# A change to a kernel

A Trainium2 kernel in raw Bass. Each change is traced through the code before it is run; then its result is given, and at the end why.

## The inputs

From the reference program:

~~~python
kernel_name = 'mk_prb_d1_jaxref_r4_0c0792'
~~~

The reference program's inputs, by name, type and shape:

~~~text
L0_attn_x: float32 [8, 512, 256]
L0_attn_Wq: float32 [256, 1024]
L0_attn_Wk: float32 [256, 256]
L0_attn_Wv: float32 [256, 256]
L0_attn_Wo: float32 [1024, 256]
L0_ffn_w_router: float32 [256]
L0_ffn_W1: float32 [256, 1024]
L0_ffn_b1: float32 [1024]
L0_ffn_W2: float32 [1024, 256]
L0_ffn_b2: float32 [256]
~~~

## The kernel

This version passes the check below. Parts that the changes do not touch are left out, as marked.

~~~python
from contextlib import ExitStack
import numpy as np
import concourse.mybir as mybir
F32 = mybir.dt.float32
F32R = mybir.dt.float32r
BF16 = mybir.dt.bfloat16
ALU = mybir.AluOpType
ACT = mybir.ActivationFunctionType
AX = mybir.AxisListType
P = 128
B, L, D = 8, 512, 256
H, KV, HD = 16, 4, 64
HALF = HD // 2
G = H // KV
F = 1024
TT = L // P
DK = D // P
FC = F // P
SEL = L // 2
RT = SEL // P
STEPS = B * KV
EPS = 1e-5
ROW_SLOPE, ROW_MAX, ROWS = HD, HD + 2, HD + 4
BIAS_LO = 32
def past(b, n):
    return not isinstance(b, int) or b >= n
class Kept:
    def __init__(self, nc, ctx):
        def sb(name, shape, dt=F32):
            return ctx.enter_context(nc.sbuf_tensor("kept_" + name, shape, dt))
        self.ident = sb("ident", [P, P])
        self.cos, self.sin = sb("cos", [P, L]), sb("sin", [P, L])
# ... lines 33 to 53 left out
def project(pe, bank, wh, wl, xT, head, done):
    columns = slice(head * HD, (head + 2) * HD)
    i = 0
    for w, part in ((wh, 0), (wl, 0), (wh, 1)):
        for k in range(DK):
            last = pe.matmul(bank[:], w[:, k, columns], xT[:, part, k], start=(i == 0), stop=(i == 3 * DK - 1))
# ... lines 60 to 67 left out
def phase_one(nc, dram, ctx, kept):
    def sb(name, shape, dt=F32):
        return ctx.enter_context(nc.sbuf_tensor(name, shape, dt))
    def ps(name):
        return ctx.enter_context(nc.psum_tensor(name, [P, 512], F32))
    def sem(name):
        return ctx.enter_context(nc.semaphore(name))
    W1h, W1l = sb("W1h", [P, DK, F], F32R), sb("W1l", [P, DK, F], F32R)
    W2h, W2l = sb("W2h", [P, FC, D], F32R), sb("W2l", [P, FC, D], F32R)
    stage = kept.work[:].rearrange("p (a n) -> p a n", a=2)
    ident, iota, iotac = kept.ident, sb("iota", [P, SEL]), sb("iotac", [P, RT])
# ... lines 79 to 110 left out
    w_hi, w_lo, mem_set, pick_set = sem("w_hi"), sem("w_lo"), sem("mem_set"), sem("pick_set")
# ... lines 112 to 124 left out
    def pipeline(eng, step, after=None):
# ... lines 126 to 159 left out
        for at in (0, BIAS_LO):
# ... lines 161 to 198 left out
    def _(pool):
# ... lines 200 to 204 left out
        for at in (0, BIAS_LO):
# ... lines 206 to 216 left out
        def step(n, f, b, par):
# ... lines 218 to 233 left out
            if n is None and f is None:
# ... lines 235 to 238 left out
                for i in range(2):
                    pool.wait_ge(kept.q_hi, i + 1)
                    pool.tensor_tensor(kept.qs[:, 0, 2 + i], kept.straight[:, i], kept.qs[:, 0, i].bitcast(F32),
                                       ALU.subtract).then_inc(kept.q_lo, 1)
# ... lines 243 to 248 left out
    def _(act):
        def step(n, f, b, par):
            if f is not None:
                for k in range(DK):
# ... lines 253 to 255 left out
                    act.activation(xTh[:, par, k], bank_xt[k][:], ACT.Copy).then_inc(xth_done, 1)
            if b is not None:
                for part, dst in enumerate((xsh, xsl)):
# ... lines 259 to 261 left out
                    act.activation(dst[:], bank_sel[part][:], ACT.Copy).then_inc(sel_done, 1)
            if f is not None:
# ... lines 264 to 266 left out
                act.activation(th[:, par], score[:, par], ACT.Tanh, scale=0.5).then_inc(th_done, 1)
# ... lines 268 to 270 left out
                act.activation(xh[:, par], xn[:, par], ACT.Copy).then_inc(xh_done, 1)
            if b is not None:
                for c2 in range(FC // 2 + 1):
# ... lines 274 to 280 left out
                    if c2 > 0:
# ... lines 282 to 284 left out
                        act.activation(gh[:, 2 * c2 - 2:2 * c2], g[:, 2 * c2 - 2:2 * c2], ACT.Copy).then_inc(gh_done, 1)
# ... lines 286 to 292 left out
            if n is None and f is None:
                for i in range(2):
                    act.wait_ge(kept.k_sum, i + 1)
                    act.activation(kept.ks[:, i], kept.ks[:, 2 + i].bitcast(F32), ACT.Copy).then_inc(kept.k_hi, 1)
                for i in range(2):
                    act.wait_ge(kept.q_sum, i + 1)
                    act.activation(kept.qs[:, 0, i], kept.straight[:, i], ACT.Copy).then_inc(kept.q_hi, 1)
            if b is not None:
                for r in range(RT):
# ... lines 302 to 304 left out
                    act.activation(yh[:, r], bank_y[r][:, 0:D], ACT.Copy).then_inc(yh_done, 1)
        def weights(i):
            if i == 1:
                for n, w in enumerate((W1h, W2h)):
                    act.wait_ge(w_in[n], 16)
                    act.activation(flat(w), stage[:, n], ACT.Copy).then_inc(w_hi, 1)
                act.wait_ge(late_in, LATE)
                act.wait_ge(mem_set, 3)
                act.activation(biasrows[0:1], bias2[0:1], ACT.Copy).then_inc(bias_hi, 1)
                act.activation(bias2h[BIAS_LO:BIAS_LO + 1].bitcast(F32R), bias2[BIAS_LO:BIAS_LO + 1],
                               ACT.Copy).then_inc(bias_hi, 1)
            if i == 2:
                act.wait_ge(attn_in, 3 * 16)
                for hi, _, at, size, scale, _ in ATTENTION:
                    act.activation(flat(hi), staged(at, size), ACT.Copy, scale=scale).then_inc(attn_hi, 1)
        pipeline(act, step, weights)
    @block.vector
    def _(dve):
        def statistics(n, slot):
            dve.wait_ge(x_in[slot], 8 * (n - slot) + 16)
            for t in range(TT):
                dve.bn_stats(stats[:, slot, t], x[:, slot, t]).then_inc(bn_done, 1)
            dve.wait_ge(bn_done, TT * (n + 1))
            even, odd = stats[:, slot, :, 1:3], stats[:, slot, :, 4:6]
            dve.tensor_tensor(both[:, 0], even, odd, ALU.add).then_inc(ag_done, 1)
            dve.tensor_tensor(both[:, 1], even, odd, ALU.subtract).then_inc(ag_done, 1)
            dve.wait_ge(ag_done, 5 * n + 2)
            dve.tensor_scalar(mean[:, slot], both[:, 0, :, 0], 0.5, None, ALU.mult).then_inc(ag_done, 1)
            dve.tensor_scalar(both[:, 2, :, 0], both[:, 0, :, 1], 1.0 / D, EPS, ALU.mult, ALU.add).then_inc(ag_done, 1)
            dve.scalar_tensor_tensor(out=both[:, 2, :, 1], in0=both[:, 1, :, 0], scalar=0.25, in1=both[:, 1, :, 0],
                                     op0=ALU.mult, op1=ALU.mult).then_inc(ag_done, 1)
            dve.wait_ge(ag_done, 5 * (n + 1))
            dve.tensor_tensor(vare[:, slot], both[:, 2, :, 0], both[:, 2, :, 1], ALU.add).then_inc(vare_done, 1)
        def normalize(n, slot):
            dve.wait_ge(rstd_done, n + 1)
            if past(n, 2):
                dve.wait_ge(xl_done, n - 1)
                dve.wait_ge(res_done, n - 1)
                dve.wait_ge(xt_mm, DK * (n - 1))
                dve.wait_ge(score_done, TT * (n - 1))
            for t in range(TT):
                dve.tensor_scalar(xn[:, slot, t], x[:, slot, t], mean[:, slot, t:t + 1], rstd[:, slot, t:t + 1],
                                  ALU.subtract, ALU.mult).then_inc(xn_done, 1)
        def weight_lo(n, lo, hi):
            dve.wait_ge(w_hi, n + 1)
            dve.tensor_tensor(flat(lo), stage[:, n], flat(hi).bitcast(F32), ALU.subtract).then_inc(w_lo, 1)
        def compare(f, par, tiles):
            for t in tiles:
                for part in range(2):
# ... lines 354 to 356 left out
                    own = score[:, par, t:t + 1]
# ... lines 358 to 366 left out
        def turn_first():
# ... lines 368 to 370 left out
            for i in range(2):
                dve.wait_ge(kept.k_mm, i + 1)
                dve.tensor_tensor(ks[:, 2 + i].bitcast(F32), bank_xt[i][:], kept.cos[:], ALU.mult).then_inc(kept.k_mul, 1)
                dve.tensor_tensor(ks[:, i].bitcast(F32), bank_xt[i][:], kept.sin[:], ALU.mult).then_inc(kept.k_mul, 1)
            dve.wait_ge(res_done, B)
            for i in range(2):
                dve.wait_ge(kept.q_mm, i + 1)
                dve.tensor_tensor(straight[:, i], bank_q[i][:], kept.cos[:], ALU.mult).then_inc(kept.q_mul, 1)
                dve.tensor_tensor(qs[:, 0, 2 + i].bitcast(F32), bank_q[i][:], kept.sin[:],
                                  ALU.mult).then_inc(kept.q_mul, 1)
            dve.wait_ge(kept.kswap_in, 16 * 4)
            for i in range(2):
                heads = ks[:, 2 + i].bitcast(F32)
                dve.tensor_tensor(heads, heads, kswapped[:, i], ALU.subtract).then_inc(kept.k_sum, 1)
            dve.wait_ge(kept.swap_in, 16 * 4)
            for i in range(2):
                dve.wait_ge(kept.q_mul, 4)
                dve.tensor_tensor(straight[:, i], straight[:, i], kept.swapped[:, i],
                                  ALU.subtract).then_inc(kept.q_sum, 1)
        def step(n, f, b, par):
# ... lines 391 to 393 left out
            if f is not None:
                for k in range(DK):
                    dve.wait_ge(xth_done, DK * f + k + 1)
                    dve.tensor_tensor(xTl[:, par, k], bank_xt[k][:], xTh[:, par, k].bitcast(F32),
                                      ALU.subtract).then_inc(xtl_done, 1)
            if n is not None and not second:
                statistics(n, 1 - par)
            if f is not None:
                dve.wait_ge(srow_mm, f + 1)
                if isinstance(f, int) and f == 0:
# ... lines 404 to 409 left out
            if f is not None:
# ... lines 411 to 413 left out
                for t in range(TT):
                    dve.tensor_scalar(Gm[:, par, t], iota[:], rk[:, par, 0, t:t + 1], rk[:, par, 1, t:t + 1],
                                      ALU.subtract, ALU.is_equal).then_inc(g_done, 1)
# ... lines 417 to 419 left out
                dve.tensor_scalar(wt[:, par], th[:, par], 0.5, 0.5, ALU.mult, ALU.add).then_inc(wt_done, 1)
            if n is not None:
                normalize(n, 1 - par)
            if b is not None:
                for r in range(RT):
                    dve.wait_ge(yh_done, RT * b + r + 1)
                    dve.tensor_tensor(yl[:, r], bank_y[r][:, 0:D], yh[:, r].bitcast(F32),
                                      ALU.subtract).then_inc(yl_done, 1)
# ... lines 428 to 434 left out
            if n is not None:
                dve.wait_ge(xn_done, TT * (n + 1))
                if isinstance(n, int) and n == 0:
                    dve.wait_ge(c_in, CONSTANTS)
                for t in range(TT):
                    dve.tensor_tensor_reduce(out=prod[:, t], in0=xn[:, 1 - par, t], in1=router[:], scale=1.0, scalar=0.0,
                                             op0=ALU.mult, op1=ALU.add,
# ... lines 442 to 444 left out
            if b is not None:
                back = 1 - par
# ... lines 447 to 450 left out
                for t in range(TT):
                    dve.wait_ge(scat_mm, TT * b + 2 * (t // 2) + 2)
                    dve.scalar_tensor_tensor(out=rs[:, t], in0=bank_back[t // 2][:, (t % 2) * D:(t % 2 + 1) * D],
                                             scalar=wt[:, back, t:t + 1], in1=res[:, back, t],
                                             op0=ALU.mult, op1=ALU.add).then_inc(rs_done, 1)
        def weights(i):
            if i == 0:
                dve.wait_ge(mem_set, 2)
            if i == 1:
# ... lines 460 to 462 left out
                dve.tensor_tensor(biasrows[lo], bias2[lo], bias2h[lo], ALU.subtract).then_inc(bias_lo, 1)
            if i == 2:
                for n, (hi, lo, at, size, scale, _) in enumerate(ATTENTION):
                    dve.wait_ge(attn_hi, n + 1)
                    dve.scalar_tensor_tensor(out=flat(lo), in0=staged(at, size), scalar=scale,
                                             in1=flat(hi).bitcast(F32), op0=ALU.mult,
                                             op1=ALU.subtract).then_inc(attn_lo, 1)
# ... lines 470 to 472 left out
    def _(pe):
        def step(n, f, b, par):
            back = 1 - par
            def rank_row():
                pe.wait_ge(rank_done, TT * (f + 1))
                for t in range(TT):
                    last = pe.transpose(bank_row[:, t * P:(t + 1) * P],
                                        rank[:, par, t:t + 1].to_broadcast([P, P]), ident[:])
                last.then_inc(rrow_mm, 1)
            def select(part, src):
                for k in range(DK):
                    for t in range(TT):
                        last = pe.matmul(bank_sel[part][:, k * SEL:(k + 1) * SEL],
                                         src[:, par, t, k * P:(k + 1) * P], Gm[:, par, t],
                                         start=(t == 0), stop=(t == TT - 1))
                last.then_inc(sel_mm, 1)
            if f is not None:
# ... lines 490 to 492 left out
                for t in range(TT):
                    last = pe.transpose(bank_row[:, t * P:(t + 1) * P],
                                        score[:, par, t:t + 1].to_broadcast([P, P]), ident[:])
                last.then_inc(srow_mm, 1)
            if b is not None:
                if isinstance(b, int) and b == 0:
                    pe.wait_ge(w_lo, 1)
                if n is None and f is None:
                    pe.wait_ge(kept.xt_in, 16)
                    pe.wait_ge(attn_lo, 3)
                    pe.wait_ge(xth_done, DK * B)
                    pe.wait_ge(xtl_done, DK * B)
# ... lines 505 to 507 left out
                if n is None and f is None:
                    pe.wait_ge(gt_done, RT * B)
# ... lines 510 to 514 left out
                for c2 in range(FC // 2):
                    if past(b, 1) or c2 >= 2:
                        pe.wait_ge(gelu_done, FC * b + 2 * (c2 - 1))
                    for c in (2 * c2, 2 * c2 + 1):
                        out = bank_h[c2 % 2][:, (c % 2) * SEL:(c % 2 + 1) * SEL]
                        i = 0
                        for w, xs in ((W1h, xsh), (W1l, xsh), (W1h, xsl)):
                            if c == 0 and i == 2 * DK:
                                pe.wait_ge(sel_done, 2 * (b + 1))
                            for k in range(DK):
                                last = pe.matmul(out, w[:, k, c * P:(c + 1) * P], xs[:, k * SEL:(k + 1) * SEL],
                                                 start=(i == 0), stop=(i == 3 * DK - 1))
                                i += 1
                    last.then_inc(h_mm, 1)
                if isinstance(b, int) and b == 0:
                    pe.wait_ge(w_lo, 2)
# ... lines 531 to 542 left out
                for r in range(RT):
                    for c in range(FC):
                        if r == 0 and c % 2 == 0:
                            pe.wait_ge(gl_done, FC // 2 * b + c // 2 + 1)
                        last = pe.matmul(bank_y[r][:, 0:D], gl[:, c, r * P:(r + 1) * P], W2h[:, c],
                                         start=False, stop=(c == FC - 1))
                    last.then_inc(y_mm, 1)
# ... lines 550 to 563 left out
            if n is not None:
                if isinstance(n, int) and n == 0:
# ... lines 566 to 569 left out
                for k in range(DK):
                    for t in range(TT):
                        last = pe.transpose(bank_xt[k][:, t * P:(t + 1) * P], xn[:, 1 - par, t, k * P:(k + 1) * P], ident[:])
                    last.then_inc(xt_mm, 1)
            if b is not None:
                pe.wait_ge(yl_done, RT * (b + 1))
                pe.wait_ge(gt_done, RT * (b + 1))
                for t in range(TT):
                    i = 0
                    for r in range(RT):
                        for part in (yh, yl):
                            last = pe.matmul(bank_back[t // 2][:, (t % 2) * D:(t % 2 + 1) * D],
                                             GT[:, back, r, t * P:(t + 1) * P], part[:, r],
                                             start=(i == 0), stop=(i == 2 * RT - 1))
                            i += 1
                    last.then_inc(scat_mm, 1)
# ... lines 586 to 589 left out
def phase_two(nc, dram, ctx, kept):
    def sb(name, shape, dt=F32):
        return ctx.enter_context(nc.sbuf_tensor("a_" + name, shape, dt))
    def ps(name, shape):
        return ctx.enter_context(nc.psum_tensor("a_" + name, shape, F32))
    def sem(name):
        return ctx.enter_context(nc.semaphore("a_" + name))
    PAIRS = H // 2
# ... lines 598 to 606 stand in the diff
    k1, k2 = sb("k1", [P, KV, L], F32R), sb("k2", [P, KV, L], F32R)
# ... lines 608 to 618 stand in the diff
    bank_f = [ps("bank_f0", [P, L]), ps("bank_f1", [P, L])]
    last_bank = (bank_m[:, 0], bank_m[:, 1], bank_s[:, 0], bank_s[:, 1])
    FIRST = (bank_m, bank_s)
    w_in, w_hi, w_lo = sem("w_in"), sem("w_hi"), sem("w_lo")
    key_rows = sem("key_rows")
    rows_set, late_rows, mem_set = sem("rows_set"), sem("late_rows"), sem("mem_set")
    slopes, keyrows = kept.slopes, kept.swapped[:, 0]
    def slope_columns(g):
        return (slopes[ROW_SLOPE:ROW_MAX, g * G:(g + 1) * G].rearrange("p (h o) -> p h o", o=1)
                .to_broadcast([ROW_MAX - ROW_SLOPE, G, L]))
    acc_in = sem("acc_in")
    q_mm, q_mul, swap_in, q_sum, q_hi, q_lo = kept.q_mm, kept.q_mul, kept.swap_in, kept.q_sum, kept.q_hi, kept.q_lo
    k_mm, k_mul, kswap_in, k_sum, k_hi, k_lo = kept.k_mm, kept.k_mul, kept.kswap_in, kept.k_sum, kept.k_hi, kept.k_lo
    v_mm, v_done, wo_mm = sem("v_mm"), sem("v_done"), sem("wo_mm")
    q1_in = [[sem(f"q1_in{g}_{n}") for n in range(2)] for g in range(KV)]
    k1_in, k2_in, v_in = ([sem(f"{n}{g}") for g in range(KV)] for n in ("k1_in", "k2_in", "v_in"))
    q2_in, max_in = [sem(f"q2_in{n}") for n in range(2)], sem("max_in")
    max_mm, max_done, maxT_mm, neg_hi, neg_lo = (
        sem("max_mm"), sem("max_done"), sem("maxT_mm"), sem("neg_hi"), sem("neg_lo"))
    score_mm, exp_done, pv_mm, psum_done, den_mm = (
# ... lines 639 to 644 stand in the diff
    def is_last(b):
        return isinstance(b, int) and b == B - 1
    def batches(eng, body):
        body(0)
        with eng.Fori(1, B - 1) as b:
            body(b)
        body(B - 1)
    def max_unit(b, g, u):
        ahead = g + (1 if u < AHEAD else 2)
        if is_last(b) and ahead >= KV:
            return None
        return b + ahead // KV, ahead % KV, (u + UNITS - AHEAD) % UNITS
    def projects(b, g):
        return not (is_last(b) and g >= 1)
    def rotates(b, g):
        return not (is_last(b) and g >= 2)
    HELD = ((2, 3, 6, 7), (1, 2, 4, 5), (2, 3, 6, 7), (1, 2, 5))
    def holds_values(b, g, u):
        if u not in HELD[g]:
            return False
# ... lines 665 to 675 stand in the diff
        def load_acc(b):
            sp.dma_start(acc[:], dram["res"][b].rearrange("(t p) d -> p t d", p=P)).then_inc(acc_in, 16)
        def store_out(b):
            sp.wait_ge(acc_done, 2 * TT * (b + 1))
            sp.dma_start(dram["out"][b].rearrange("(t p) d -> p t d", p=P), acc[:]).then_inc(out_done, 16)
# ... lines 681 to 689 left out
        def place_q1(f, g, n):
# ... lines 691 to 693 left out
            for j in range(2):
                sp.dma_start(q1[0:HD, g, 2 * n + j].bitcast(F32),
                             qs[j * HD:(j + 1) * HD, f % 2, n].bitcast(F32)).then_inc(q1_in[g][n], 16)
        def place_k1(f, b, g):
# ... lines 698 to 701 left out
            sp.dma_start(k1[0:HD, g].bitcast(F32), ks[j * HD:(j + 1) * HD, n].bitcast(F32)).then_inc(k1_in[g], 16)
        def place_k2(f, b, g):
# ... lines 704 to 707 left out
            for part, src in ((1, n), (0, 2 + n)):
                sp.dma_start(k2[part * HD:(part + 1) * HD, g].bitcast(F32),
                             ks[j * HD:(j + 1) * HD, src].bitcast(F32)).then_inc(k2_in[g], 16)
        def place_v(f, b, g):
# ... lines 712 to 714 left out
            sp.dma_start(v[:, g], vs[:, :, g * HD:(g + 1) * HD]).then_inc(v_in[g], 16)
        def place_q2(b, g):
            f, slot = 4 * b + g, g % 2
# ... lines 718 to 720 left out
            heads = q2[:, slot].rearrange("p (n j) l -> p n j l", j=2)
            for part in range(2):
                for j in range(2):
                    sp.dma_start(heads[part * HD:(part + 1) * HD, :, j].bitcast(F32),
                                 qs[j * HD:(j + 1) * HD, slot, 2 * part:2 * part + 2].bitcast(F32)).then_inc(q2_in[slot], 16)
        def place_max(f, g):
            for row, src, ready in ((ROW_MAX, nmh, neg_hi), (ROW_MAX + 1, nml, neg_lo)):
                sp.wait_ge(ready, f + 1)
                sp.dma_start(q1[row:row + 1, g].rearrange("o h (t c) -> o (h t) c", c=P).bitcast(F32),
                             src[0:G * TT, :].bitcast(F32)).then_inc(max_in, 16)
# ... lines 731 to 746 left out
        sp.wait_ge(kept.rs_out, 16 * B)
        load_acc(0)
        def body(b):
            for g in range(KV):
                s = 4 * b + g
                if not (is_last(b) and g == KV - 1):
# ... lines 753 to 760 left out
                if g == 3 and not is_last(b):
# ... lines 762 to 767 left out
                if g == 2 and not is_last(b):
# ... lines 769 to 771 left out
                if g == 2 and not is_last(b):
                    place_k2(s + 2, b + 1, 0)
                if g == 0 and not is_last(b):
                    sp.wait_ge(q_mm, 2 * (s + 4))
                    load_xt(sp, dram, kept, b + 1)
                if g == 1 and not is_last(b):
                    swap_keys(b + 1)
                if not (is_last(b) and g == KV - 1):
# ... lines 780 to 782 left out
                if g == KV - 1 and not is_last(b):
                    place_v(s + 1, b + 1, 0)
                    place_v(s + 2, b + 1, 1)
        for b in range(B):
            body(b)
        store_out(B - 1)
        sp.wait_ge(out_done, 16 * B)
    @block.gpsimd
    def _(pool):
        pool.memset(mx[:], 0.0).then_inc(mem_set, 1)
        pool.memset(ones[:], 1.0).then_inc(mem_set, 1)
        def lo_queries(f, slot, n):
            pool.wait_ge(q_hi, 2 * f + n + 1)
            pool.tensor_tensor(qs[:, slot, 2 + n], straight[:, n], qs[:, slot, n].bitcast(F32),
                               ALU.subtract).then_inc(q_lo, 1)
        def lo_keys(b, n):
# ... lines 799 to 818 stand in the diff
            lo_queries(1, 1, n)
        def body(b):
            for g in range(KV):
# ... lines 822 to 833 stand in the diff
                        lo_queries(s + 2, g % 2, 1)
# ... lines 835 to 842 stand in the diff
        act.preload_act_table_set("natural_log_exp_and_others")
        def keys_hi(b, n):
            act.wait_ge(k_sum, 2 * b + n + 1)
            act.activation(ks[:, n], ks[:, 2 + n].bitcast(F32), ACT.Copy).then_inc(k_hi, 1)
        def queries_hi(f, b, g, n):
            slot = g % 2
            if past(f, 2):
                placed, last = (b, g - 2) if g >= 2 else (b - 1, g + 2)
                act.wait_ge(q1_in[last][n], Q1_IN * (placed + 1))
            act.wait_ge(q_sum, 2 * f + n + 1)
            act.activation(qs[:, slot, n], straight[:, n], ACT.Copy).then_inc(q_hi, 1)
        def values(b, half, bank=None):
            act.wait_ge(v_mm, 2 * b + half + 1)
            act.wait_ge(k_sum, 2 * (b + 1))
            if past(b, 1):
                for g in range(KV):
                    act.wait_ge(v_in[g], V_IN * b)
# ... lines 860 to 886 stand in the diff
        for half in range(2):
            values(0, half, (bank_o, bank_d)[half])
        act.wait_ge(w_in, 16)
        act.activation(flat(Woh), stage, ACT.Copy).then_inc(w_hi, 1)
        for n in range(2):
            queries_hi(1, 0, 1, n)
        act.wait_ge(kept.slopes_in, 16)
        for g in (2, 3):
            act.activation(q1[ROW_SLOPE:ROW_MAX, g], slope_columns(g), ACT.Copy).then_inc(late_rows, 1)
        def body(b):
            for g in range(KV):
                s = 4 * b + g
                before = (b, g - 1) if g else (b - 1, KV - 1)
                for u in range(UNITS):
                    n, kt, r = UNITS * s + u, u % TT, 2 * s + u // TT
                    act.wait_ge(score_mm, n + 1)
                    if past(b, 1) or n >= TT:
                        act.wait_ge(pv_mm, n - TT + 1)
# ... lines 905 to 936 stand in the diff
        dve.wait_ge(kept.keyrows_in, 16)
        dve.tensor_copy(k1[ROW_SLOPE:ROWS, 0], keyrows[ROW_SLOPE:ROWS, :]).then_inc(rows_set, 1)
        for g in range(2):
            dve.tensor_copy(q1[ROW_SLOPE:ROW_MAX, g], slope_columns(g)).then_inc(rows_set, 1)
        def turn_queries(f, b, g, n):
            slot = g % 2
# ... lines 943 to 947 left out
            dve.tensor_tensor(straight[:, n], bank_f[n][:], cos[:], ALU.mult).then_inc(q_mul, 1)
            if past(f, 2):
                placed, last = (b, g - 2) if g >= 2 else (b - 1, g + 2)
                dve.wait_ge(q2_in[slot], Q2_IN * (2 * placed + last // 2 + 1))
            dve.tensor_tensor(qs[:, slot, 2 + n].bitcast(F32), bank_f[n][:], sin[:], ALU.mult).then_inc(q_mul, 1)
        def sum_queries(f, n):
            dve.wait_ge(swap_in, SWAP_IN * (f + 1))
            dve.wait_ge(q_mul, 4 * (f + 1))
            dve.tensor_tensor(straight[:, n], straight[:, n], swapped[:, n], ALU.subtract).then_inc(q_sum, 1)
        def turn_keys(b, n):
# ... lines 958 to 962 left out
            dve.tensor_tensor(ks[:, 2 + n].bitcast(F32), bank_f[n][:], cos[:], ALU.mult).then_inc(k_mul, 1)
            dve.tensor_tensor(ks[:, n].bitcast(F32), bank_f[n][:], sin[:], ALU.mult).then_inc(k_mul, 1)
        def sum_keys(b, n):
            dve.wait_ge(kswap_in, SWAP_IN * (b + 1))
            heads = ks[:, 2 + n].bitcast(F32)
            dve.tensor_tensor(heads, heads, kswapped[:, n], ALU.subtract).then_inc(k_sum, 1)
        def maxima(b, g, i, bank=bank_m):
            f, parity = 4 * b + g, g % 2
# ... lines 971 to 997 stand in the diff
            dve.wait_ge(wo_mm, n + 1)
            if half == 0:
                dve.wait_ge(acc_in, 16 * (b + 1))
            else:
                dve.wait_ge(acc_done, n - TT + 1)
            dve.tensor_tensor(acc[:, t], bank[:, 0:D], acc[:, t], ALU.add).then_inc(acc_done, 1)
# ... lines 1004 to 1016 left out
        def body(b):
# ... lines 1018 to 1022 left out
            for g in range(KV):
                s = 4 * b + g
                for u in range(UNITS):
                    if u == 5 and not (is_last(b) and g == KV - 1):
                        negate(s + 1)
                    if (m := max_unit(b, g, u)):
                        maxima(*m)
                    if g % 2 == 1 and u < 3:
                        add_part(g, u + 1)
# ... lines 1032 to 1052 stand in the diff
    def _(pe):
        def after_query(f, n):
            pe.wait_ge(q_mul, 4 * f + 2 * n + 2)
        def after_key(b, n):
            pe.wait_ge(k_mul, 4 * b + 2 * n + 2)
        def after_values(b, n):
# ... lines 1059 to 1061 left out
        def queries(g, n):
            project(pe, bank_f[n], Wqh, Wql, xT, G * g + 2 * n, q_mm)
        def keys(n):
            project(pe, bank_f[n], Wkh, Wkl, xT, 2 * n, k_mm)
        def values(half, bank=None):
            bank = bank_f[half] if bank is None else bank
            for t in (2 * half, 2 * half + 1):
                i = 0
                for part, w in ((0, Wvh), (1, Wvh), (0, Wvl)):
                    for k in range(DK):
                        last = pe.matmul(bank[:, (t % 2) * KV * HD:(t % 2 + 1) * KV * HD],
# ... lines 1073 to 1075 left out
            last.then_inc(v_mm, 1)
        def output(b, half, t):
            pe.wait_ge(ol_done, PAIRS * b + OT * (half + 1))
            i = 0
            for part, w in ((oh, Woh), (ol, Woh), (oh, Wol)):
                for q in range(OT):
                    last = pe.matmul(bank_f[t % 2][:, 0:D], part[:, q, t * P:(t + 1) * P], w[:, OT * half + q],
                                     start=(i == 0), stop=(i == 3 * OT - 1))
                    i += 1
            last.then_inc(wo_mm, 1)
        def last_output():
            def project_pair(pair, parts, start, stop):
                for t in range(TT):
                    for i, (part, w) in enumerate(parts):
                        last = pe.matmul(last_bank[t][:, 0:D], part[:, pair, t * P:(t + 1) * P], w[:, OT + pair],
                                         start=start and i == 0, stop=stop)
                    if stop:
                        last.then_inc(wo_mm, 1)
            for pair in range(OT - 1):
                pe.wait_ge(ol_done, PAIRS * B - OT + pair + 1)
                project_pair(pair, ((oh, Woh), (ol, Woh), (oh, Wol)), pair == 0, False)
            pe.wait_ge(oh_done, PAIRS * B)
            project_pair(OT - 1, ((oh, Woh), (oh, Wol)), False, False)
            pe.wait_ge(ol_done, PAIRS * B)
            project_pair(OT - 1, ((ol, Woh),), False, True)
        def maxima(b, g, i, bank=bank_m, behind=0):
            f = 4 * b + g
            if i == 0:
                pe.wait_ge(k1_in[g], K1_IN * (b + 1))
                if isinstance(f, int) and f in (2, 3):
# ... lines 1106 to 1108 left out
            if past(f, 1) or i > behind:
                pe.wait_ge(max_done, UNITS * f + i - behind)
            h = i // 2
            for j in range(2):
                t = 2 * (i % 2) + j
                last = pe.matmul(bank[:, j], q1[0:ROW_MAX, g, h, t * P:(t + 1) * P], k1[0:ROW_MAX, g],
                                 start=True, stop=True)
            last.then_inc(max_mm, 1)
# ... lines 1117 to 1123 stand in the diff
        def scores(b, g, u):
            s, kt = 4 * b + g, u % TT
            if u == 0:
                pe.wait_ge(max_in, MAX_IN * (s + 1))
                pe.wait_ge(k2_in[g], K2_IN * (b + 1))
# ... lines 1129 to 1131 left out
            else:
                pe.wait_ge(max_done, UNITS + UNITS - AHEAD)
            for j in range(2):
                h = 2 * (u // TT) + j
                pe.matmul(bank_s[:, j], k1[0:ROWS, g, kt * P:(kt + 1) * P], q1[0:ROWS, g, h], start=True, stop=False)
                last = pe.matmul(bank_s[:, j], k2[:, g, kt * P:(kt + 1) * P], q2[:, g % 2, h], start=False, stop=True)
            last.then_inc(score_mm, 1)
        def weighted_values(b, g, u):
            s = 4 * b + g
            kt, r = u % TT, 2 * s + u // TT
            pe.wait_ge(exp_done, UNITS * s + u + 1)
            if u == 0:
                pe.wait_ge(v_in[g], V_IN * (b + 1))
            if kt == 0 and past(r, 1):
                pe.wait_ge(raw_done, r)
# ... lines 1147 to 1160 stand in the diff
        for half in range(2):
            values(half, (bank_o, bank_d)[half])
        pe.wait_ge(rows_set, 3)
        pe.wait_ge(key_rows, KV - 1)
        pe.wait_ge(mem_set, 2)
# ... lines 1166 to 1174 left out
        def body(b):
            def output_part(g, t):
                bank = t % 2
                if g == 0 and past(b, 1):
                    after_query(4 * b + 3, bank)
# ... lines 1180 to 1183 left out
                if g == 2:
                    if is_last(b):
                        after_output(b - 1, 1, 2 + bank)
                    else:
                        after_query(4 * b + 5, bank)
                    if isinstance(b, int) and b == 0 and t == 0:
                        pe.wait_ge(w_lo, 1)
# ... lines 1191 to 1194 left out
            def queries_part(g, n):
# ... lines 1196 to 1200 left out
                elif g == 1 and not is_last(b):
# ... lines 1202 to 1210 left out
            for g in range(KV):
                s = 4 * b + g
                nxt = not is_last(b)
                for u in range(UNITS):
                    scores(b, g, u)
                    if u == 5 and not (is_last(b) and g == KV - 1):
# ... lines 1217 to 1221 left out
                    if u in (2, 3) and g == 1 and nxt:
# ... lines 1223 to 1231 left out
                        queries_part(g, n)
                    if u in (5, 6) and g == 3 and nxt:
                        after_query(s + 3, u - 5)
                        values(u - 5)
                    if u in (6, 7) and g % 2 == 0:
# ... lines 1237 to 1246 stand in the diff
                            weighted_values(b, n // UNITS, n % UNITS)
# ... lines 1248 to 1260 stand in the diff
        kept = Kept(nc, both)
        with ExitStack() as ctx:
            phase_one(nc, dram, ctx, kept)
        with ExitStack() as ctx:
            phase_two(nc, dram, ctx, kept)
def host_arrays(L0_attn_x, L0_attn_Wq, L0_attn_Wk, L0_attn_Wv, L0_attn_Wo, L0_ffn_w_router,
# ... lines 1267 to 1269 left out
    angle = (np.arange(L, dtype=np.float32)[:, None]
             * (np.float32(1.0) / np.float32(10000.0) ** (np.arange(0, HD, 2, dtype=np.float32) / np.float32(HD)))[None])
# ... lines 1272 to 1274 left out
    pos = np.arange(L, dtype=np.float32)
    return {
# ... lines 1277 to 1280 left out
        "Wo": rows(L0_attn_Wo, H * HD // P),
# ... lines 1282 to 1286 left out
        "cos": np.ascontiguousarray(np.tile(np.cos(angle).T, (4, 1))),
        "sin": np.ascontiguousarray(np.tile(np.concatenate([-np.sin(angle).T, np.sin(angle).T]), (2, 1))),
        "ident": np.eye(P, dtype=np.float32),
# ... lines 1290 to 1295 left out
def kernel(**inputs):
# ... lines 1297 to 1302 left out
    dram["xt"] = nc.dram_tensor("scratch_xt", [B, 2, P, DK, L], F32R).ap()
    dram["res"] = nc.dram_tensor("scratch_res", [B, L, D], F32).ap()
    dram["out"] = nc.dram_tensor("out", [B, L, D], F32, kind="ExternalOutput").ap()
# ... lines 1306 to 1308 left out
~~~

## The check

Each version is built for the chip and then run in the instruction-level simulator with its race detector on. The run must end, and the outputs must be finite and agree with the reference within bounds. A version can fail by a data race, a semaphore race, a deadlock, NaN or inf, wrong values, a read of memory that it has not written, or a refusal by the build. The simulator fills memory that was never written with NaN and refuses most reads of bytes that still belong to an earlier tile. The race detector takes semaphore waits and drains, with what follows from them, as order. Queue order serves between TensorE's matmuls and transposes, except in the row-tile case below; on another engine it does not order a compute instruction's write after an earlier compute instruction's read, whatever the distance. It also counts as data races, when nothing orders them, two engines on one PSUM bank and 32-partition quadrant, reads included; two matmuls from different row tiles of one tiling mode into one bank and quadrant; and two Pool instructions in which different Q7 cores both read or both write the same 16 partitions, the cores being counted from each operand's start partition. A wait on an engine's compute instruction covers its earlier compute instructions. Most reads of SBUF or PSUM bytes last written under another tensor's name are refused, padding included.

## Change 1, to the kernel above

~~~diff
--- before.py
+++ after.py
@@ -598,9 +598,10 @@
     OT = PAIRS // 2
     UNITS = TT * G // 2
     AHEAD = 5
+    MAX_ROW = 96
     Wqh, Wql, Wkh, Wkl, Wvh, Wvl = kept.Wqh, kept.Wql, kept.Wkh, kept.Wkl, kept.Wvh, kept.Wvl
     Woh, Wol = sb("Woh", [P, PAIRS, D], F32R), sb("Wol", [P, PAIRS, D], F32R)
-    cos, sin, ident, ones = kept.cos, kept.sin, kept.ident, sb("ones", [P, HD])
+    cos, sin, ident, ones = kept.cos, kept.sin, kept.ident, sb("ones", [P, 32])
     xT, xt_in, acc = kept.xT, kept.xt_in, kept.acc
     straight, swapped, qs, ks = kept.straight, kept.swapped, kept.qs, kept.ks
     q1, q2 = sb("q1", [P, KV, G, L], F32R), sb("q2", [P, 2, G, L], F32R)
@@ -608,11 +609,12 @@
     vs, v = sb("vs", [P, TT, KV * HD]), sb("v", [P, KV, TT, HD])
     kswapped = vs[:].rearrange("p (n t) d -> p n (t d)", n=2)
     mx = sb("mx", [P, 2, P])
-    nmh, nml = sb("nmh", [P, P], F32R), sb("nml", [P, P], F32R)
+    nmh, nml = k1[MAX_ROW:P, 0, 0:P], k1[MAX_ROW:P, 1, 0:P]
     p = sb("p", [P, TT, 2, L])
-    psum = sb("psum", [P, 2, L])
-    outs = sb("outs", [P, 4, L])
-    rden, o_raw, o = outs[:, 0], outs[:, 1], outs[:, 2:4]
+    psum = sb("psum", [P, G, L])
+    inverse, o = psum[:, 2:4], sb("o", [P, 3, L])
+    rden = inverse[:, 0]
+    TILE = (0, 64, 32, 96)
     oh, ol = sb("oh", [P, OT, L], F32R), sb("ol", [P, OT, L], F32R)
     bank_m, bank_s = ps("bank_m", [P, 2, L]), ps("bank_s", [P, 2, L])
     bank_o, bank_d = ps("bank_o", [P, L]), ps("bank_d", [P, L])
@@ -639,6 +641,7 @@
         sem("score_mm"), sem("exp_done"), sem("pv_mm"), sem("psum_done"), sem("den_mm"))
     raw_done = sem("raw_done")
     ln_done, rden_done, first_done, newton_done = sem("ln_done"), sem("rden_done"), sem("first_done"), sem("newton_done")
+    spread_done = sem("spread_done")
     o_done, oh_done, ol_done = sem("o_done"), sem("oh_done"), sem("ol_done")
     acc_done, out_done = sem("acc_done"), sem("out_done")
     SWAP_IN, Q1_IN, Q2_IN, K1_IN, K2_IN, V_IN, MAX_IN = 16 * 4, 16 * 2, 16 * 4, 16, 16 * 2, 16, 16 * 2
@@ -665,11 +668,11 @@
         if isinstance(b, int) and b == 0 and (g, u) in ((0, 6), (0, 7)):
             return False
         return not is_last(b) or (g, u) in ((0, 2), (0, 3), (0, 6), (0, 7), (1, 1), (2, 6), (2, 7), (3, 1))
-    def odd_sums(g):
+    def sums_unit(g):
         return 1 if g % 2 == 0 else 0
-    def even_sums(g):
-        return 5 if g % 2 == 0 else 6
-    stage = outs[:].rearrange("p n l -> p (n l)")
+    def raw_slot(g, half):
+        return 2 if half else g % 2
+    stage = psum[:].rearrange("p n l -> p (n l)")
     block = ctx.enter_context(nc.Block())
     @block.sync
     def _(sp):
@@ -799,20 +802,28 @@
             pool.wait_ge(k_hi, 2 * b + n + 1)
             pool.tensor_tensor(ks[:, 2 + n], ks[:, 2 + n].bitcast(F32), ks[:, n].bitcast(F32),
                                ALU.subtract).then_inc(k_lo, 1)
-        def output_lo(r, half, slot):
+        def output_lo(r, raw, slot):
             pool.wait_ge(oh_done, r + 1)
-            pool.tensor_tensor(ol[:, slot], o[:, half], oh[:, slot].bitcast(F32), ALU.subtract).then_inc(ol_done, 1)
+            pool.tensor_tensor(ol[:, slot], o[:, raw], oh[:, slot].bitcast(F32), ALU.subtract).then_inc(ol_done, 1)
         def add_weights(s, u):
             n, kt, r = UNITS * s + u, u % TT, 2 * s + u // TT
+            sums = psum[:, 0:2] if u < TT else psum[:, 2:4]
             if kt == 1:
                 pool.wait_ge(exp_done, n + 1)
-                if past(r, 1):
-                    pool.wait_ge(den_mm, r)
-                pool.tensor_tensor(psum[:], p[:, 0], p[:, 1], ALU.add).then_inc(psum_done, 1)
+                if isinstance(s, int) and s == 0 and u == 1:
+                    pool.wait_ge(w_lo, 1)
+                if past(s, 1):
+                    if u < TT:
+                        pool.wait_ge(den_mm, s)
+                    else:
+                        pool.wait_ge(o_done, 2 * s)
+                pool.tensor_tensor(sums, p[:, 0], p[:, 1], ALU.add).then_inc(psum_done, 1)
             elif kt > 1:
                 pool.wait_ge(exp_done, n + 1)
                 pool.wait_ge(psum_done, 3 * r + kt - 1)
-                pool.tensor_tensor(psum[:], psum[:], p[:, kt], ALU.add).then_inc(psum_done, 1)
+                pool.tensor_tensor(sums, sums, p[:, kt], ALU.add).then_inc(psum_done, 1)
+        for n in range(2):
+            lo_queries(0, 0, n)
         pool.wait_ge(w_hi, 1)
         pool.tensor_tensor(flat(Wol), stage, flat(Woh).bitcast(F32), ALU.subtract).then_inc(w_lo, 1)
         for n in range(2):
@@ -822,12 +833,12 @@
                 s = 4 * b + g
                 for u in range(UNITS):
                     if u == 5 and (past(b, 1) or g > 0):
-                        output_lo(2 * s - 1, 1, (2 * g - 1) % OT)
+                        output_lo(2 * s - 2, raw_slot(g - 1, 0), (2 * g - 2) % OT)
                     add_weights(s, u)
+                    if u == 5 and (past(b, 1) or g > 0):
+                        output_lo(2 * s - 1, raw_slot(g - 1, 1), (2 * g - 1) % OT)
                     if u == 2 and rotates(b, g):
                         lo_queries(s + 2, g % 2, 0)
-                    if u == 3 and (past(b, 1) or g > 0):
-                        output_lo(2 * s - 2, 0, (2 * g - 2) % OT)
                     if u == 3 and g == 2 and not is_last(b):
                         lo_keys(b + 1, 0)
                     if u == 4 and rotates(b, g):
@@ -835,8 +846,8 @@
                     if u == 0 and g == 3 and not is_last(b):
                         lo_keys(b + 1, 1)
         batches(pool, body)
-        output_lo(2 * STEPS - 2, 0, OT - 2)
-        output_lo(2 * STEPS - 1, 1, OT - 1)
+        output_lo(2 * STEPS - 2, raw_slot(KV - 1, 0), OT - 2)
+        output_lo(2 * STEPS - 1, raw_slot(KV - 1, 1), OT - 1)
     @block.scalar
     def _(act):
         act.dma_start(stage, dram["Wo"]).then_inc(w_in, 16)
@@ -860,27 +871,24 @@
             act.activation(vs[:, 2 * half:2 * half + 2].rearrange("p t d -> p (t d)"),
                            (bank_f[half] if bank is None else bank)[:],
                            ACT.Copy).then_inc(v_done, 1)
-        def output_raw(r):
+        def output_raw(s, g, half):
+            r, back = 2 * s + half, 2 if half else 4
             act.wait_ge(pv_mm, TT * (r + 1))
-            if past(r, 1):
-                act.wait_ge(o_done, r)
-            else:
-                act.wait_ge(w_lo, 1)
-            act.activation(o_raw[:], bank_o[:], ACT.Copy).then_inc(raw_done, 1)
-        def invert(r):
-            act.wait_ge(den_mm, r + 1)
-            if past(r, 1):
-                act.wait_ge(newton_done, r)
-            act.activation(rden[:], bank_d[:], ACT.Ln).then_inc(ln_done, 1)
-            act.wait_ge(ln_done, r + 1)
-            act.activation(rden[:], rden[:], ACT.Exp, scale=-1.0).then_inc(rden_done, 1)
-        def output_hi(r, half, slot, b, g):
+            if past(r, back):
+                act.wait_ge(ol_done, r - back + 1)
+            act.activation(o[:, raw_slot(g, half)], bank_o[:], ACT.Copy).then_inc(raw_done, 1)
+        def invert(s):
+            act.wait_ge(den_mm, s + 1)
+            act.activation(rden, bank_d[:], ACT.Ln).then_inc(ln_done, 1)
+            act.wait_ge(ln_done, s + 1)
+            act.activation(rden, rden, ACT.Exp, scale=-1.0).then_inc(rden_done, 1)
+        def output_hi(r, raw, slot, b, g):
             act.wait_ge(o_done, r + 1)
             if g >= 2:
                 act.wait_ge(wo_mm, 2 * TT * b + TT)
             elif past(b, 1):
                 act.wait_ge(wo_mm, 2 * TT * b)
-            act.activation(oh[:, slot], o[:, half], ACT.Copy).then_inc(oh_done, 1)
+            act.activation(oh[:, slot], o[:, raw], ACT.Copy).then_inc(oh_done, 1)
         act.wait_ge(kept.keyrows_in, 16)
         for g in range(1, KV):
             act.activation(k1[ROW_SLOPE:ROWS, g], keyrows[ROW_SLOPE:ROWS, :], ACT.Copy).then_inc(key_rows, 1)
@@ -905,32 +913,29 @@
                         act.wait_ge(psum_done, 3 * (r - 1) + max(kt, 1))
                     act.activation(p[:, kt], bank_s[:], ACT.Exp).then_inc(exp_done, 1)
                     if u == 0 and (past(b, 1) or g > 0):
-                        output_raw(2 * s - 1)
+                        output_raw(s - 1, g - 1, 1)
+                    if u == 1 and (past(b, 1) or g > 0):
+                        invert(s - 1)
                     if u == 1 and g == 2 and not is_last(b):
                         keys_hi(b + 1, 0)
                     if u == (2 if g == 2 else 1) and rotates(b, g):
                         queries_hi(s + 2, b + (g + 2) // KV, (g + 2) % KV, 0)
-                    if u == 2 and (past(b, 1) or g > 0):
-                        invert(2 * s - 1)
-                    if u == (3 if g == 2 else 2) and (past(b, 1) or g > 0):
-                        output_hi(2 * s - 2, 0, (2 * g - 2) % OT, *before)
                     if u == 3 and rotates(b, g):
                         queries_hi(s + 2, b + (g + 2) // KV, (g + 2) % KV, 1)
                     if u == 4 and (past(b, 1) or g > 0):
-                        output_hi(2 * s - 1, 1, (2 * g - 1) % OT, *before)
+                        for half in range(2):
+                            output_hi(2 * s - 2 + half, raw_slot(g - 1, half), (2 * g - 2 + half) % OT, *before)
                     if u == 4:
-                        output_raw(2 * s)
-                    if u == 6:
-                        invert(2 * s)
+                        output_raw(s, g, 0)
                     if u in (6, 7) and g == 3 and not is_last(b):
                         values(b + 1, u - 6)
                     if u == 7 and g == 2 and not is_last(b):
                         keys_hi(b + 1, 1)
         batches(act, body)
-        output_raw(2 * STEPS - 1)
-        output_hi(2 * STEPS - 2, 0, OT - 2, B - 1, KV - 1)
-        invert(2 * STEPS - 1)
-        output_hi(2 * STEPS - 1, 1, OT - 1, B - 1, KV - 1)
+        output_raw(STEPS - 1, KV - 1, 1)
+        invert(STEPS - 1)
+        for half in range(2):
+            output_hi(2 * STEPS - 2 + half, raw_slot(KV - 1, half), OT - 2 + half, B - 1, KV - 1)
     @block.vector
     def _(dve):
         dve.wait_ge(kept.slopes_in, 16)
@@ -971,27 +976,36 @@
             dve.wait_ge(max_mm, UNITS * f + i + 1)
             if i == 0 and past(f, 2):
                 dve.wait_ge(maxT_mm, f - 1)
-            dve.tensor_reduce(mx[:, parity, 2 * i:2 * i + 2], bank[:], axis=AX.X, op=ALU.max).then_inc(max_done, 1)
+            dve.tensor_reduce(mx[:, parity, MAX_ROW + 2 * i:MAX_ROW + 2 * i + 2], bank[:], axis=AX.X, op=ALU.max).then_inc(max_done, 1)
         def negate(f):
             dve.wait_ge(maxT_mm, f + 1)
             if past(f, 1):
                 dve.wait_ge(max_in, MAX_IN * f)
-            dve.tensor_scalar(nmh[:], bank_d[:, 0:P], -1.0, None, ALU.mult).then_inc(neg_hi, 1)
+            dve.tensor_scalar(nmh, bank_d[MAX_ROW:P, 0:P], -1.0, None, ALU.mult).then_inc(neg_hi, 1)
             dve.wait_ge(neg_hi, f + 1)
-            dve.scalar_tensor_tensor(out=nml[:], in0=bank_d[:, 0:P], scalar=-1.0, in1=nmh[:].bitcast(F32),
+            dve.scalar_tensor_tensor(out=nml, in0=bank_d[MAX_ROW:P, 0:P], scalar=-1.0, in1=nmh.bitcast(F32),
                                      op0=ALU.mult, op1=ALU.subtract).then_inc(neg_lo, 1)
-        def normalize(r, half):
-            dve.wait_ge(rden_done, r + 1)
-            dve.tensor_tensor(bank_d[:], bank_d[:], rden[:], ALU.mult).then_inc(first_done, 1)
-            dve.wait_ge(first_done, r + 1)
-            dve.scalar_tensor_tensor(out=bank_d[:], in0=bank_d[:], scalar=-2.0, in1=rden[:], op0=ALU.add,
+        def newton(s):
+            dve.wait_ge(rden_done, s + 1)
+            dve.tensor_tensor(bank_d[:], bank_d[:], rden, ALU.mult).then_inc(first_done, 1)
+            dve.wait_ge(first_done, s + 1)
+            dve.scalar_tensor_tensor(out=rden, in0=bank_d[:], scalar=-2.0, in1=rden, op0=ALU.add,
                                      op1=ALU.mult).then_inc(newton_done, 1)
-            dve.wait_ge(newton_done, r + 1)
-            dve.wait_ge(raw_done, r + 1)
-            if past(r, 2):
-                dve.wait_ge(ol_done, r - 1)
-            dve.scalar_tensor_tensor(out=o[:, half], in0=bank_d[:], scalar=-1.0, in1=o_raw[:], op0=ALU.mult,
-                                     op1=ALU.mult).then_inc(o_done, 1)
+        def spread(s):
+            dve.wait_ge(newton_done, s + 1)
+            dve.tensor_copy(inverse[:, 1], inverse[:, 0]).then_inc(spread_done, 1)
+            dve.wait_ge(spread_done, 5 * s + 1)
+            for half, own in enumerate((0, 32)):
+                for at in (0, HD):
+                    dve.tensor_copy(inverse[at + 32 - own:at + 64 - own, half],
+                                    inverse[at + own:at + own + 32, half]).then_inc(spread_done, 1)
+        def normalize(s, g):
+            dve.wait_ge(spread_done, 5 * (s + 1))
+            for half in range(2):
+                raw = o[:, raw_slot(g, half)]
+                dve.wait_ge(raw_done, 2 * s + half + 1)
+                dve.scalar_tensor_tensor(out=raw, in0=inverse[:, half], scalar=-1.0, in1=raw, op0=ALU.mult,
+                                         op1=ALU.mult).then_inc(o_done, 1)
         def add_output(b, half, t, bank=None):
             bank = bank_f[t % 2] if bank is None else bank
             n = 2 * TT * b + TT * half + t
@@ -1032,21 +1046,24 @@
                     n = u - (1 if g == 2 else 0)
                     if n in (0, 1) and rotates(b, g):
                         sum_queries(s + 2, n)
-                    if u in (0, 2) and g == 2 and not is_last(b):
-                        sum_keys(b + 1, u // 2)
+                    if u in (0, 4) and g == 2 and not is_last(b):
+                        sum_keys(b + 1, u // 4)
                     if u in (3, 4) and g == 1 and not is_last(b):
                         turn_keys(b + 1, u - 3)
+                    if u == 2 and (past(b, 1) or g > 0):
+                        newton(s - 1)
+                        spread(s - 1)
                     if u == 3 and (past(b, 1) or g > 0):
-                        normalize(2 * s - 1, 1)
+                        normalize(s - 1, g - 1)
                     n = u - (5 if g == 1 else 4)
                     if n in (0, 1) and projects(b, g):
                         turn_queries(s + 3, b + (g + 3) // KV, (g + 3) % KV, n)
                     if u == 7 and g % 2 == 0:
                         add_part(g, 0)
-                    if u == 7:
-                        normalize(2 * s, 0)
         batches(dve, body)
-        normalize(2 * STEPS - 1, 1)
+        newton(STEPS - 1)
+        spread(STEPS - 1)
+        normalize(STEPS - 1, KV - 1)
         for t in range(TT):
             add_output(B - 1, 1, t, last_bank[t])
     @block.tensor
@@ -1117,7 +1134,7 @@
         def transpose_maxima(f, parity):
             pe.wait_ge(max_done, UNITS * (f + 1))
             if past(f, 2):
-                pe.wait_ge(o_done, 2 * (f - 1))
+                pe.wait_ge(newton_done, f - 1)
             if past(f, 1):
                 pe.wait_ge(neg_lo, f)
             pe.transpose(bank_d[:, 0:P], mx[:, parity], ident[:]).then_inc(maxT_mm, 1)
@@ -1147,14 +1164,14 @@
             for j in range(2):
                 last = pe.matmul(bank_o[j * HD:(j + 1) * HD], v[:, g, kt], p[:, kt, j], start=(kt == 0), stop=(kt == TT - 1))
             last.then_inc(pv_mm, 1)
-        def row_sums(r, transposed):
-            pe.wait_ge(psum_done, 3 * (r + 1))
-            if past(r, 1):
-                pe.wait_ge(o_done, r)
-            if transposed is not None:
-                pe.wait_ge(neg_lo, transposed + 1)
-            for j in range(2):
-                last = pe.matmul(bank_d[j * HD:(j + 1) * HD], ones[:], psum[:, j], start=True, stop=True)
+        def row_sums(s, transposed):
+            pe.wait_ge(psum_done, 6 * (s + 1))
+            if past(s, 1):
+                pe.wait_ge(newton_done, s)
+            if transposed:
+                pe.wait_ge(neg_lo, s + 2)
+            for h in range(G):
+                last = pe.matmul(bank_d[TILE[h]:TILE[h] + 32], ones[:], psum[:, h], start=True, stop=True)
             last.then_inc(den_mm, 1)
         for n in range(2):
             queries(1, n)
@@ -1237,10 +1254,8 @@
                         output_part(g, u - 6)
                     if holds_values(b, g, u):
                         continue
-                    if u == odd_sums(g) and g % 2 == 0 and (past(b, 1) or g > 0):
-                        row_sums(2 * s - 1, None)
-                    if u == even_sums(g) and g % 2 == 1:
-                        row_sums(2 * s, s + 1 if nxt or g < KV - 1 else None)
+                    if u == sums_unit(g) and g % 2 == 0 and (past(b, 1) or g > 0):
+                        row_sums(s - 1, True)
                     upto = UNITS * g + u - (0 if (g, u) == (1, 3) and nxt else 1)
                     for n in range(done, upto + 1):
                         if n >= 0:
@@ -1248,13 +1263,11 @@
                         elif past(b, 1):
                             weighted_values(b - 1, KV - 1, UNITS - 1)
                     done = upto + 1
-                    if u == odd_sums(g) and g % 2 == 1:
-                        row_sums(2 * s - 1, None)
-                    if u == even_sums(g) and g % 2 == 0:
-                        row_sums(2 * s, s + 1)
+                    if u == sums_unit(g) and g % 2 == 1:
+                        row_sums(s - 1, True)
         batches(pe, body)
         weighted_values(B - 1, KV - 1, UNITS - 1)
-        row_sums(2 * STEPS - 1, None)
+        row_sums(STEPS - 1, False)
         last_output()
 def build_program(nc, dram):
     with ExitStack() as both:
~~~

### Trace

1. The hunks, in order:
 - Constants: `MAX_ROW = 96`; `ones` narrows to [P, 32].
 - Buffers: `nmh`/`nml` become views of `k1[96:128, 0 or 1, 0:P]`. `psum` grows to [P, 4, 512], with `inverse` = `psum[:, 2:4]` and `rden` = `psum[:, 2]`. `o` is [P, 3, L] and `TILE` is new.
 - `spread_done` is added; `sums_unit`, `raw_slot` and `stage` over `psum`.
 - Pool: `output_lo`, `add_weights` waits, a new prologue loop `lo_queries(0, 0, n)`, and a moved `output_lo`.
 - ACT: `output_raw`, `invert`, `output_hi`.
 - DVE: `maxima` columns, `negate`, `newton`, `spread`, `normalize`, and `sum_keys` at u = 0, 4.
 - PE: `transpose_maxima`, `row_sums` and their call sites.

2. `nmh`/`nml` in `k1`. The printed readers of `k1` take `k1[0:ROW_MAX]` and `k1[0:ROWS]`, which is partitions 0..67, so partitions 96..127 are separate. `maxima` writes columns 96+2i for i = 0..7, which is 96..111. The transpose puts them on partitions 96..111 of `bank_d`; `negate` reads 96..127, and `src[0:G * TT]` is 16 rows. All columns of `mx` come from the memset. Input and output start in quadrant 3. These bytes are consistent.

3. `row_sums(s)`. Four matmuls with M = 32 write partitions 0, 64, 32 and 96, all with K = 128, so there is one row tile, each group in its own quadrant. The PSUM page of the Trainium skill makes the zero region a bank times the quadrants written, so `start=True` in one quadrant leaves the others alone. Heads 0 and 2 land in partitions 0..31 and 32..63; heads 1 and 3 in 64..95 and 96..127.

4. `spread`. `inverse[:, 1]` copies all of `inverse[:, 0]`. Half 0 then writes 32..63 from 0..31 and 96..127 from 64..95; half 1 writes 0..31 from 32..63 and 64..95 from 96..127. That makes 1 + 4 = 5 increments, matching `5 * (s + 1)`. `bank_o` holds heads 0, 1 and then 2, 3 on 64-partition halves, so the values match. The wait on `5 * s + 1` orders the first copy before the overwrites. `newton` leaves (d·r − 2)·r, negative, and `normalize` multiplies by −1.

5. Does `psum[:, 2:4]` get overwritten too early? ACT writes `rden` after `den_mm >= s + 1`, when all four sums have been read. Pool writes it again at u = 5 after `o_done >= 2 * s`. For s = 1 that is 2, both halves of unit 0. `psum[:, 0:2]` waits on `den_mm >= s`. In unit 0, `w_lo >= 1` covers the read of `stage`. No gap here.

6. `bank_d` turns. In unit s, `row_sums(s - 1, True)` waits `neg_lo >= s + 1`, which is `negate(s)` from unit s − 1. `transpose_maxima(s + 1)` waits `newton_done >= s`, which `newton(s - 1)` gives at u = 2. For s = 1 the values are 2 and 1; for s = 31, `neg_lo` 32. The final `row_sums(31, False)` waits `psum_done` 192 and `newton_done` 31, both reached. No cycle forms: PE at u = 0 or 1, ACT at 1, DVE at 2, PE at 5.

7. `o` slots. Half 0 uses g % 2 and waits `ol_done >= r - 3`; half 1 uses slot 2 and waits `ol_done >= r - 1`. With s = 2, r = 4 waits for 1 (r = 0, same slot), and r = 5 waits for 4 (r = 3, same slot). At g = 0, `raw_slot(-1, 0)` is 1, equal to the slot for g = 3. Pool produces r = 2s − 2 and 2s − 1 in order at u = 5, after ACT's `oh` at u = 4. It closes.

8. The new prologue loop on Pool: `lo_queries(0, 0, n)`. Who wrote this low part before? In `phase_one`, under `if n is None and f is None`, Pool already has
 `pool.tensor_tensor(kept.qs[:, 0, 2 + i], kept.straight[:, i], kept.qs[:, 0, i].bitcast(F32), ALU.subtract).then_inc(kept.q_lo, 1)`.
 The diff leaves that standing, and `q_lo` in `phase_two` is `kept.q_lo`. So f = 0 already has its low part and `q_lo` = 2. The new loop writes `qs[:, 0, 2]` and `qs[:, 0, 3]` a second time and takes `q_lo` to 4, before `lo_queries(1, 1, n)` takes it to 6 where it was 4.

9. Is the second pass ordered against the other users? Its only wait is `q_hi >= n + 1`, met in `phase_one`. It reads `straight[:, n]`. DVE's `turn_queries(1, ...)` writes `straight[:, n]` with the next projection. Before the change, the low pass for f = 0 finished in `phase_one`. Now a second read sits in the new block. The waits of lines 943 to 947 are left out, but a `q_lo` wait for f = 0 could ask for at most 2, and `phase_one` already supplied 2. PE's `mem_set` wait covers only the memsets, issued before the new reads. Nothing printed makes DVE wait for the two new subtractions.

10. The write side. `place_q2(0, 0)` sends `qs[:, 0, 2:4]` to `q2` by DMA. A threshold for f = 0 is again met at `q_lo` = 2, so the DMA read of the same bytes and Pool's rewrite are unordered. If `straight` already holds f = 1, the rewrite also puts a wrong low part there.

11. Later trips. Thresholds numbered by f (Pool's own calls number f as 0, 1, s + 2) are now met two increments early. For f = 1, a target of 4 is met by the duplicate, before `lo_queries(1, 1, n)` has written `qs[:, 1, 2:4]`. The offset stays for every f: for s = 5, `lo_queries(7, ...)` should bring `q_lo` to 16, yet 16 stands after f = 6. Consumers relying on this count, `place_q2` and the reuse of `straight`, then lose their order against Pool. The increments are all Pool's own, one after another, so this is a data hazard rather than rival increments on a semaphore.

12. `sum_keys(b + 1, 1)` moves from u = 2 to u = 4. ACT's `keys_hi(b + 1, 1)` comes at u = 7, and the values at g = 3. No circular wait appears.

13. Weighing. The reworked denominators, slots and `bank_d` turns hold by count. The duplicated low pass does not: it leaves `straight` and `qs[:, 0, 2:4]` accessed by Pool with no order against DVE and DMA, and shifts `q_lo` by two throughout. The thresholds sit in omitted lines, which leaves some doubt. Wrong values could follow, but a race detector would meet the unordered pair first. A data race is forecast.

Verdict before the run: it fails with a data race (chance of passing: 10 in 100).

### Result

The version failed with a data race.

~~~text
RaceCondition: Single-core race (core 0)
WRITE(kept_work) without proper synchronization with prior op READ(kept_work) which is Pool instruction #74, but this WRITE is only synchronized with Pool instructions through #71.
Prior Instruction I-3695 :  PL TensorTensor wait:S[rope_q_hi]>=1 out=[dt.float32r@kept_qs_set+1024:[[4096, 128], [1, 512]]] in=[dt.float32@kept_work_set+2048:[[4096, 128], [1, 512]], dt.float32@kept_qs_set:[[4096, 128], [1, 512]]] op=AluOpType.subtract  update:S[rope_q_lo]++1
Current Instruction I-5156 : DVE TensorTensor wait:S[rope_q_sum]>=2 out=[dt.float32@kept_work_set+2048:[[4096, 128], [1, 512]]] in=[dt.float32@a_bank_f0_set:[[512, 128], [1, 512]], dt.float32@kept_cos_set:[[512, 128], [1, 512]]] op=AluOpType.mult  update:S[rope_q_mul]++1
Prior Instruction Traceback:
  File
~~~

## Trying a fix

Step 8 found it, and step 9 the race: Pool #74, waiting `rope_q_hi` >= 1, is the added `lo_queries(0, 0, 0)` reading `straight[:, 0]`. DVE's rewrite from `a_bank_f0_set` is covered only through Pool #71. `phase_one` already supplies this low part, so the added loop must go.

~~~diff
--- before.py
+++ after.py
@@ -823,6 +823,4 @@
                 pool.wait_ge(psum_done, 3 * r + kt - 1)
                 pool.tensor_tensor(sums, sums, p[:, kt], ALU.add).then_inc(psum_done, 1)
-        for n in range(2):
-            lo_queries(0, 0, n)
         pool.wait_ge(w_hi, 1)
         pool.tensor_tensor(flat(Wol), stage, flat(Woh).bitcast(F32), ALU.subtract).then_inc(w_lo, 1)
~~~

Without the loop, `q_lo` enters the second block at 2 and reaches 4 after `lo_queries(1, 1, n)`, as in the passing version, so every left-out threshold counts the right subtraction again. No wait needs the removed increments. The remaining risk is a fault that stopping early hid, in the `bank_d` turns, the three `o` slots or the shared `psum`. Those close by count on the printed lines, so a pass is likely. Chance of passing: 88 in 100.

The patched version passed the check.

The run confirms that the printed lines need only `phase_one`'s low part for f = 0; the patched version was not run on a chip. The patch cures the fault: the late read of `straight` and the rewrite of `qs[:, 0, 2:4]` are gone. It gives up only the added loop, and no other printed place repeats a producer. That every `q_lo` threshold in left-out lines counts rightly was an inference; the pass agrees with it.

## Why change 1 failed

The deciding rule is the check's: a write after another engine's read is ordered only by semaphore waits or drains, with what follows from them. A count that was reached before the read, such as one that `phase_one` already supplied, does not cover it. The Trainium skill's architecture overview likewise calls unsynced concurrent access a real hazard. Before the change, Pool's only low pass for f = 0 was the one in `phase_one`, which DVE's waits covered, probably through `q_lo` in left-out lines. A chip is exposed as well: DVE can overwrite `straight` before Pool reads it, leaving a wrong low part. Not run on a chip.

The trace in hindsight. The forecast was right, and for the right cause. Step 8 decided it by finding the second producer of the f = 0 low part, and step 9 named the pair reported. The message settles step 9's doubt about the omitted waits: they do not cover the repeat. Step 10's DMA pair and step 11's early thresholds rested on omitted wait lines; the message does not name them, and the patched version lacks the repeat behind both. Recounted, `q_lo` does reach 16 after f = 6 with the repeat, against 14 without it. The patched version keeps the denominator, slot and `bank_d` changes closed in steps 2 to 7, and it passed with them together; no run tested one of them alone.

To carry over. When a change adds a producer call at the head of a phase, check whether an earlier phase already did that work on the same kept buffer and semaphore; a repeat can read its inputs after another engine is free to overwrite them, and its increments let later thresholds on that count be met early unless they are raised to match.
